# A change to a kernel

A Trainium2 kernel in raw Bass. Each change is traced through the code before it is run; then its result is given, and at the end why.

## The kernel

This version passes the check below.

~~~python
from contextlib import ExitStack
import concourse.bass as bass
from concourse import mybir
F32 = mybir.dt.float32
I32 = mybir.dt.int32
U32 = mybir.dt.uint32
ALU = mybir.AluOpType
ACT = mybir.ActivationFunctionType
P = 128
Q = 32
QUADS = P // Q
SLOTS = 32
GROUP = 4
BANKS = 2
EARLY = 24
EARLY_CHUNKS = EARLY // QUADS
def pair_place(f, g):
    if g < EARLY:
        return Q * (g // EARLY_CHUNKS) + f, g % EARLY_CHUNKS
    return Q * (g - EARLY) + f, EARLY_CHUNKS
def dlrm_tower(nc, dense, ids, tables, w1_dense, w1_pairs, w2, vectors, out):
    B, D = dense.shape
    F = len(tables) + 1
    LATE = F - EARLY
    TILES = B // P
    N1, N2 = w1_dense.shape[2], w2.shape[2]
    C1, C2 = N1 // P, N2 // P
    CHUNKS = EARLY_CHUNKS + 1
    GROUPS = [range(k, min(k + GROUP, F)) for k in range(0, F, GROUP)]
    NG = len(GROUPS)
    EARLY_GROUPS = EARLY // GROUP
    PAR = 2
    STEPS = TILES // PAR
    assert C1 == 4 and C2 == 2 and D == P and TILES % PAR == 0 and LATE <= QUADS and PAR * NG % BANKS == 0
    ids_rows = ids.rearrange("(p t) f -> p t f", t=TILES)
    dense_rows = dense.rearrange("(p t) d -> p t d", t=TILES)
    with ExitStack() as ctx:
        def sb(name, shape, dt=F32):
            return ctx.enter_context(nc.sbuf_tensor(name, shape, dt))
        def ps(name, shape):
            return ctx.enter_context(nc.psum_tensor(name, shape, F32))
        def sem(name):
            return ctx.enter_context(nc.semaphore(name))
        ids_sb = sb("ids_sb", [P, PAR, F - 1], I32)
        rows = sb("rows", [P, PAR, F, D])
        cols = sb("cols", [P, PAR, P, SLOTS])
        pairs = sb("pairs", [P, PAR, CHUNKS, P])
        identity = sb("identity", [P, P])
        w1d = sb("w1d", [P, 2, N1])
        w1ds = sb("w1ds", [P, N1])
        w1p = sb("w1p", [P, CHUNKS, N1])
        w2s = sb("w2s", [P, C1, N2])
        vec = sb("vec", [P, C1 + C2 + C2])
        h1 = sb("h1", [P, C1, P])
        h2 = sb("h2", [P, C2, P])
        y = sb("y", [1, B])
        b1, b2, w3 = vec[:, 0:C1], vec[:, C1:C1 + C2], vec[:, C1 + C2:C1 + 2 * C2]
        y_tiles = y[:, :].rearrange("o (q k i r) -> o i r k q", k=QUADS, i=STEPS, r=PAR)
        turned = ps("turned", [P, BANKS, GROUP, P])
        gram_early = ps("gram_early", [P, Q, SLOTS])
        gram_late = ps("gram_late", [P, 512])
        gram_late_v = gram_late[:, 0:Q * QUADS * LATE].rearrange("p (q k g) -> p q k g", q=Q, k=QUADS)
        H2, Y = slice(2 * P, 3 * P), slice(3 * P, 4 * P)
        layer_ps = ps("layer_ps", [P, 2, 4 * P])
        y_ps = layer_ps[0:1, 1, Y]
        def h1_ps(n):
            c = n % (C1 // 2)
            return layer_ps[:, n // (C1 // 2), c * P:(c + 1) * P]
        ids_landed = [sem(f"ids_landed{r}") for r in range(PAR)]
        dense_landed = [sem(f"dense_landed{r}") for r in range(PAR)]
        gathered = [[sem(f"gathered{r}_{k}") for k in range(NG)] for r in range(PAR)]
        w1d_landed = sem("w1d_landed")
        w1p_landed = sem("w1p_landed")
        w2_landed = sem("w2_landed")
        vec_landed = sem("vec_landed")
        identity_zeroed = sem("identity_zeroed")
        identity_ready = sem("identity_ready")
        pads_zeroed = sem("pads_zeroed")
        w1d_summed = sem("w1d_summed")
        group_turned = [sem(f"group_turned{b}") for b in range(BANKS)]
        group_copied = [sem(f"group_copied{b}") for b in range(BANKS)]
        early_done = sem("early_done")
        late_done = [sem(f"late_done{r}") for r in range(PAR)]
        early_moved = {e: sem(f"early_moved_{e}") for e in ("act", "dve")}
        late_moved = {e: sem(f"late_moved_{e}") for e in ("act", "dve")}
        h1_done = [sem(f"h1_done{r}") for r in range(PAR)]
        h1_relued = {e: sem(f"h1_relued_{e}") for e in ("act", "dve")}
        h2_done = sem("h2_done")
        h2_relued = {e: sem(f"h2_relued_{e}") for e in ("act", "dve")}
        y_done = sem("y_done")
        y_copied = sem("y_copied")
        y_stored = sem("y_stored")
        def bank(r, k):
            return (r * NG + k) % BANKS
        def uses(i, r, k, b):
            return i * (PAR * NG // BANKS) + (r * NG + k + BANKS - 1 - b) // BANKS
        block = ctx.enter_context(nc.Block())
        @block.sync
        def _(sp):
            with sp.Fori(0, STEPS) as i:
                for r in range(PAR):
                    sp.wait_ge(late_done[r], i)
                    sp.dma_start(ids_sb[:, r, :], ids_rows[:, i * PAR + r, :]).then_inc(ids_landed[r], 16)
                    sp.dma_start(rows[:, r, 0, :], dense_rows[:, i * PAR + r, :]).then_inc(dense_landed[r], 16)
            sp.wait_ge(y_copied, TILES)
            sp.dma_start(out.rearrange("b o -> o b"), y[:]).then_inc(y_stored, 16)
            sp.wait_ge(y_stored, 16)
        @block.gpsimd
        def _(pool):
            pool.memset(identity[:], 0.0).then_inc(identity_zeroed, 1)
            pool.wait_ge(identity_zeroed, 1)
            pool.affine_select(out=identity[:], in_=identity[:], compare_op=ALU.not_equal, fill=1.0, base=0,
                               pattern=[[-1, P]], channel_multiplier=1).then_inc(identity_ready, 1)
            with pool.Fori(0, STEPS) as i:
                for r in range(PAR):
                    pool.wait_ge(late_done[r], i)
                    pool.wait_ge(ids_landed[r], (i + 1) * 16)
                    pool.nop(nofuse=True)
                    for k in range(NG):
                        for f in GROUPS[k]:
                            if f == 0:
                                continue
                            index = ids_sb[:, r, f - 1:f].bitcast(U32)
                            pool.indirect_dma_start(
                                rows[:, r, f, :], None, tables[f - 1],
                                bass.IndirectOffsetOnAxis(ap=index, axis=0)).then_inc(gathered[r][k], 16)
        @block.tensor
        def _(pe):
            def transposes(i, r, k):
                b = bank(r, k)
                if k == 0:
                    pe.wait_ge(dense_landed[r], (i + 1) * 16)
                n_gathers = len(GROUPS[k]) - (k == 0)
                pe.wait_ge(gathered[r][k], (i + 1) * (16 * n_gathers))
                pe.wait_ge(group_copied[b], uses(i, r, k, b))
                for n, f in enumerate(GROUPS[k]):
                    last = pe.transpose(turned[:, b, n, :], rows[:, r, f, :], identity[:])
                last.then_inc(group_turned[b], 1)
            def gram_of_early(i, r):
                for b in range(BANKS):
                    pe.wait_ge(group_copied[b], uses(i, r, EARLY_GROUPS, b))
                for e in early_moved:
                    pe.wait_ge(early_moved[e], i * PAR + r)
                for q in range(Q):
                    for quad in range(QUADS):
                        c = cols[:, r, QUADS * q + quad, 0:EARLY]
                        last = pe.matmul(gram_early[Q * quad:Q * quad + EARLY, q, 0:EARLY], c, c,
                                         start=True, stop=True)
                last.then_inc(early_done, 1)
            def gram_of_late(i, r):
                for b in range(BANKS):
                    pe.wait_ge(group_copied[b], uses(i, r, NG, b))
                for e in late_moved:
                    pe.wait_ge(late_moved[e], i * PAR + r)
                four = cols[:, r, :, :].rearrange("d (q k) f -> d q k f", k=QUADS)
                for q in range(Q):
                    last = pe.matmul(gram_late[:, q * QUADS * LATE:(q + 1) * QUADS * LATE],
                                     four[:, q, :, :].rearrange("d k f -> d (k f)"), four[:, q, :, EARLY:F],
                                     start=True, stop=True)
                last.then_inc(late_done[r], 1)
            def layer1(i, r, late):
                if not late:
                    for e in early_moved:
                        pe.wait_ge(early_moved[e], i * PAR + (r + 1))
                    pe.wait_ge(y_copied, i * PAR + r)
                    dense_cols = cols[:, r, :, 0].rearrange("d (q k) -> d k q", k=QUADS)
                    for n in range(C1):
                        pe.matmul(h1_ps(n), w1ds[:, n * P:(n + 1) * P], dense_cols,
                                  start=(n % (C1 // 2) == 0), stop=False, skip_group_check=True)
                    for c in range(EARLY_CHUNKS):
                        for n in range(C1):
                            pe.matmul(h1_ps(n), w1p[:, c, n * P:(n + 1) * P], pairs[:, r, c, :],
                                      start=False, stop=False, skip_group_check=True)
                else:
                    for e in late_moved:
                        pe.wait_ge(late_moved[e], i * PAR + (r + 1))
                    rows_used_here = Q * LATE
                    for n in range(C1):
                        last = pe.matmul(h1_ps(n), w1p[0:rows_used_here, EARLY_CHUNKS, n * P:(n + 1) * P],
                                         pairs[0:rows_used_here, r, EARLY_CHUNKS, :],
                                         start=False, stop=True, skip_group_check=True)
                    last.then_inc(h1_done[r], 1)
            def layer2(i, r):
                for e in h1_relued:
                    pe.wait_ge(h1_relued[e], i * PAR + (r + 1))
                for m in range(C2):
                    for n in range(C1):
                        last = pe.matmul(layer_ps[:, m, H2], w2s[:, n, m * P:(m + 1) * P], h1[:, n, :],
                                         start=(n == 0), stop=(n == C1 - 1))
                last.then_inc(h2_done, 1)
            def layer3(i, r):
                for e in h2_relued:
                    pe.wait_ge(h2_relued[e], i * PAR + (r + 1))
                for m in range(C2):
                    last = pe.matmul(y_ps, w3[:, m:m + 1], h2[:, m, :], start=(m == 0), stop=(m == C2 - 1))
                last.then_inc(y_done, 1)
            pe.wait_ge(identity_ready, 1)
            pe.wait_ge(pads_zeroed, 1)
            pe.wait_ge(w1d_summed, 1)
            pe.wait_ge(w1p_landed, 16)
            pe.wait_ge(w2_landed, 16)
            pe.wait_ge(vec_landed, 16)
            with pe.Fori(0, STEPS) as i:
                for r in range(PAR):
                    for k in range(EARLY_GROUPS):
                        transposes(i, r, k)
                    gram_of_early(i, r)
                    for k in range(EARLY_GROUPS, NG):
                        transposes(i, r, k)
                    gram_of_late(i, r)
                    layer1(i, r, late=False)
                    layer1(i, r, late=True)
                    layer2(i, r)
                    layer3(i, r)
        def copy_group(eng, copy, i, r, k):
            b = bank(r, k)
            eng.wait_ge(group_turned[b], uses(i, r, k, b) + 1)
            if k < BANKS:
                eng.wait_ge(late_done[r], i)
                eng.wait_ge(h1_done[r], i)
            n = len(GROUPS[k])
            f0 = GROUPS[k][0]
            copy(cols[:, r, :, f0:f0 + n].rearrange("d b f -> d f b"),
                 turned[:, b, 0:n, :]).then_inc(group_copied[b], 1)
        def move_early(eng, copy, i, r, quads, moved):
            eng.wait_ge(early_done, i * PAR + (r + 1))
            eng.wait_ge(h1_done[r], i)
            for quad in quads:
                for j in range(QUADS):
                    last = copy(pairs[Q * j:Q * j + EARLY, r, 0:EARLY_CHUNKS, Q * quad:Q * quad + Q],
                                gram_early[Q * quad:Q * quad + EARLY, :, EARLY_CHUNKS * j:EARLY_CHUNKS * (j + 1)]
                                .rearrange("f q c -> f c q"))
            last.then_inc(moved, 1)
        def move_late(eng, copy, i, r, quads, moved):
            eng.wait_ge(late_done[r], i + 1)
            for quad in quads:
                for j in range(LATE):
                    last = copy(pairs[Q * j:Q * j + Q, r, EARLY_CHUNKS, Q * quad:Q * quad + Q],
                                gram_late_v[Q * quad:Q * quad + Q, :, quad, j])
            last.then_inc(moved, 1)
        @block.scalar
        def _(act):
            act.dma_start(w1d[:], w1_dense).then_inc(w1d_landed, 16)
            act.dma_start(vec[:], vectors).then_inc(vec_landed, 16)
            act.dma_start(w1p[:], w1_pairs).then_inc(w1p_landed, 16)
            act.dma_start(w2s[:], w2).then_inc(w2_landed, 16)
            act.wait_ge(vec_landed, 16)
            act.wait_ge(pads_zeroed, 1)
            with act.Fori(0, STEPS) as i:
                for r in range(PAR):
                    for k in range(EARLY_GROUPS):
                        if bank(r, k) == 1:
                            copy_group(act, act.copy, i, r, k)
                    move_early(act, act.copy, i, r, (0, 1), early_moved["act"])
                    for k in range(EARLY_GROUPS, NG):
                        if bank(r, k) == 1:
                            copy_group(act, act.copy, i, r, k)
                    move_late(act, act.copy, i, r, (0, 1), late_moved["act"])
                    act.wait_ge(h1_done[r], i + 1)
                    act.wait_ge(h2_done, i * PAR + r)
                    for n in range(C1 // 2):
                        last = act.activation(h1[:, n, :], h1_ps(n), ACT.Relu, bias=b1[:, n:n + 1])
                    last.then_inc(h1_relued["act"], 1)
                    act.wait_ge(h2_done, i * PAR + (r + 1))
                    act.wait_ge(y_done, i * PAR + r)
                    act.activation(h2[:, 0, :], layer_ps[:, 0, H2], ACT.Relu,
                                   bias=b2[:, 0:1]).then_inc(h2_relued["act"], 1)
        @block.vector
        def _(dve):
            dve.memset(cols[:, :, :, F:SLOTS], 0.0)
            dve.memset(pairs[:], 0.0).then_inc(pads_zeroed, 1)
            dve.wait_ge(w1d_landed, 16)
            dve.tensor_tensor(w1ds[:], w1d[:, 0, :], w1d[:, 1, :], ALU.add).then_inc(w1d_summed, 1)
            dve.wait_ge(vec_landed, 16)
            dve.wait_ge(pads_zeroed, 1)
            with dve.Fori(0, STEPS) as i:
                for r in range(PAR):
                    for k in range(EARLY_GROUPS):
                        if bank(r, k) == 0:
                            copy_group(dve, dve.tensor_copy, i, r, k)
                    move_early(dve, dve.tensor_copy, i, r, (2, 3), early_moved["dve"])
                    for k in range(EARLY_GROUPS, NG):
                        if bank(r, k) == 0:
                            copy_group(dve, dve.tensor_copy, i, r, k)
                    move_late(dve, dve.tensor_copy, i, r, (2, 3), late_moved["dve"])
                    dve.wait_ge(h1_done[r], i + 1)
                    dve.wait_ge(h2_done, i * PAR + r)
                    for n in range(C1 // 2, C1):
                        last = dve.tensor_scalar(h1[:, n, :], h1_ps(n), b1[:, n:n + 1], 0.0, ALU.add, ALU.max)
                    last.then_inc(h1_relued["dve"], 1)
                    dve.wait_ge(h2_done, i * PAR + (r + 1))
                    dve.wait_ge(y_done, i * PAR + r)
                    dve.tensor_scalar(h2[:, 1, :], layer_ps[:, 1, H2], b2[:, 1:2], 0.0, ALU.add,
                                      ALU.max).then_inc(h2_relued["dve"], 1)
                    dve.wait_ge(y_done, i * PAR + (r + 1))
                    dve.tensor_copy(y_tiles[:, i, r, :, :],
                                    y_ps.rearrange("o (k q) -> o k q", k=QUADS)).then_inc(y_copied, 1)
def kernel(**inputs):
    import numpy as np
    import concourse.bacc as bacc
    from concourse.bass_utils import run_bass_kernel_spmd
    a = {k: np.ascontiguousarray(v) for k, v in inputs.items()}
    dense, ids = a["r_dense_features"], a["ids"]
    tables = [a[f"tbl_{n}"] for n in range(ids.shape[1])]
    w1, w2, w3 = a["W_top1"], a["W_top2"], a["W_top3"]
    D, F, N1 = dense.shape[1], len(tables) + 1, w1.shape[1]
    w1_dense = np.ascontiguousarray(np.stack([w1[:D], w1[-D:]], axis=1))
    w1_pairs = np.zeros((P, EARLY_CHUNKS + 1, N1), w1.dtype)
    row = D
    for f in range(F):
        for g in range(f + 1, F):
            w1_pairs[pair_place(f, g)] = w1[row]
            row += 1
    arrays = {
        "dense": dense, "ids": ids,
        **{f"table{n}": t for n, t in enumerate(tables)},
        "w1_dense": w1_dense, "w1_pairs": w1_pairs,
        "w2": np.ascontiguousarray(w2.reshape(N1 // P, P, -1).transpose(1, 0, 2)),
        "vectors": np.concatenate([v.reshape(-1, P).T for v in (a["b_top1"], a["b_top2"], w3)], axis=1),
    }
    nc = bacc.Bacc("TRN2", target_bir_lowering=False, num_devices=1)
    ap = {k: nc.dram_tensor(k, v.shape, mybir.dt.from_np(v.dtype), kind="ExternalInput").ap()
          for k, v in arrays.items()}
    out = nc.dram_tensor("out", (dense.shape[0], 1), F32, kind="ExternalOutput").ap()
    dlrm_tower(nc, ap["dense"], ap["ids"], [ap[f"table{n}"] for n in range(len(tables))],
               ap["w1_dense"], ap["w1_pairs"], ap["w2"], ap["vectors"], out)
    arrays = {k: np.ascontiguousarray(v) for k, v in arrays.items()}
    return run_bass_kernel_spmd(nc, [arrays], core_ids=[0]).results[0]["out"]
~~~

## The check

Each version is built for the chip and then run in the instruction-level simulator with its race detector on. The run must end, and the outputs must be finite and agree with the reference within bounds. A version can fail by a data race, a semaphore race, a deadlock, NaN or inf, wrong values, a read of memory that it has not written, or a refusal by the build. The simulator fills memory that was never written with NaN and refuses most reads of bytes that still belong to an earlier tile.

## Change 1, to the kernel above

~~~diff
--- before.py
+++ after.py
@@ -12,26 +12,30 @@
 SLOTS = 32
 GROUP = 4
 BANKS = 2
-EARLY = 24
-EARLY_CHUNKS = EARLY // QUADS
+PASSES = ((0, 16), (16, 28))
+def chunks(g0, g1):
+    return (g1 - g0) // QUADS
 def pair_place(f, g):
-    if g < EARLY:
-        return Q * (g // EARLY_CHUNKS) + f, g % EARLY_CHUNKS
-    return Q * (g - EARLY) + f, EARLY_CHUNKS
+    chunk0 = 0
+    for g0, g1 in PASSES:
+        if g < g1:
+            return SLOTS * ((g - g0) // chunks(g0, g1)) + f, chunk0 + (g - g0) % chunks(g0, g1)
+        chunk0 += chunks(g0, g1)
 def dlrm_tower(nc, dense, ids, tables, w1_dense, w1_pairs, w2, vectors, out):
     B, D = dense.shape
     F = len(tables) + 1
-    LATE = F - EARLY
     TILES = B // P
     N1, N2 = w1_dense.shape[2], w2.shape[2]
     C1, C2 = N1 // P, N2 // P
-    CHUNKS = EARLY_CHUNKS + 1
+    FIRST, SECOND = PASSES
+    CF, CS = chunks(*FIRST), chunks(*SECOND)
+    WIDE = QUADS * (FIRST[1] - FIRST[0])
     GROUPS = [range(k, min(k + GROUP, F)) for k in range(0, F, GROUP)]
     NG = len(GROUPS)
-    EARLY_GROUPS = EARLY // GROUP
+    FIRST_GROUPS = FIRST[1] // GROUP
     PAR = 2
     STEPS = TILES // PAR
-    assert C1 == 4 and C2 == 2 and D == P and TILES % PAR == 0 and LATE <= QUADS and PAR * NG % BANKS == 0
+    assert C1 == 4 and C2 == 2 and D == P and TILES % PAR == 0 and PAR * NG % BANKS == 0
     ids_rows = ids.rearrange("(p t) f -> p t f", t=TILES)
     dense_rows = dense.rearrange("(p t) d -> p t d", t=TILES)
     with ExitStack() as ctx:
@@ -44,11 +48,11 @@
         ids_sb = sb("ids_sb", [P, PAR, F - 1], I32)
         rows = sb("rows", [P, PAR, F, D])
         cols = sb("cols", [P, PAR, P, SLOTS])
-        pairs = sb("pairs", [P, PAR, CHUNKS, P])
+        pairs = sb("pairs", [P, PAR, CF + CS, P])
         identity = sb("identity", [P, P])
         w1d = sb("w1d", [P, 2, N1])
         w1ds = sb("w1ds", [P, N1])
-        w1p = sb("w1p", [P, CHUNKS, N1])
+        w1p = sb("w1p", [P, CF + CS, N1])
         w2s = sb("w2s", [P, C1, N2])
         vec = sb("vec", [P, C1 + C2 + C2])
         h1 = sb("h1", [P, C1, P])
@@ -57,15 +61,11 @@
         b1, b2, w3 = vec[:, 0:C1], vec[:, C1:C1 + C2], vec[:, C1 + C2:C1 + 2 * C2]
         y_tiles = y[:, :].rearrange("o (q k i r) -> o i r k q", k=QUADS, i=STEPS, r=PAR)
         turned = ps("turned", [P, BANKS, GROUP, P])
-        gram_early = ps("gram_early", [P, Q, SLOTS])
-        gram_late = ps("gram_late", [P, 512])
-        gram_late_v = gram_late[:, 0:Q * QUADS * LATE].rearrange("p (q k g) -> p q k g", q=Q, k=QUADS)
-        H2, Y = slice(2 * P, 3 * P), slice(3 * P, 4 * P)
+        gram = ps("gram", [P, Q, WIDE])
         layer_ps = ps("layer_ps", [P, 2, 4 * P])
-        y_ps = layer_ps[0:1, 1, Y]
-        def h1_ps(n):
-            c = n % (C1 // 2)
-            return layer_ps[:, n // (C1 // 2), c * P:(c + 1) * P]
+        h1_ps = [layer_ps[:, n // 2, n % 2 * P:(n % 2 + 1) * P] for n in range(C1)]
+        h2_ps = [layer_ps[:, m, 2 * P:3 * P] for m in range(C2)]
+        y_ps = layer_ps[0:1, 1, 3 * P:4 * P]
         ids_landed = [sem(f"ids_landed{r}") for r in range(PAR)]
         dense_landed = [sem(f"dense_landed{r}") for r in range(PAR)]
         gathered = [[sem(f"gathered{r}_{k}") for k in range(NG)] for r in range(PAR)]
@@ -75,34 +75,37 @@
         vec_landed = sem("vec_landed")
         identity_zeroed = sem("identity_zeroed")
         identity_ready = sem("identity_ready")
-        pads_zeroed = sem("pads_zeroed")
+        cols_zeroed = sem("cols_zeroed")
         w1d_summed = sem("w1d_summed")
+        rows_free = [sem(f"rows_free{r}") for r in range(PAR)]
         group_turned = [sem(f"group_turned{b}") for b in range(BANKS)]
         group_copied = [sem(f"group_copied{b}") for b in range(BANKS)]
-        early_done = sem("early_done")
-        late_done = [sem(f"late_done{r}") for r in range(PAR)]
-        early_moved = {e: sem(f"early_moved_{e}") for e in ("act", "dve")}
-        late_moved = {e: sem(f"late_moved_{e}") for e in ("act", "dve")}
-        h1_done = [sem(f"h1_done{r}") for r in range(PAR)]
-        h1_relued = {e: sem(f"h1_relued_{e}") for e in ("act", "dve")}
-        h2_done = sem("h2_done")
-        h2_relued = {e: sem(f"h2_relued_{e}") for e in ("act", "dve")}
+        first_done = sem("first_done")
+        first_moved = [sem(f"first_moved_{e}") for e in ("act", "dve")]
+        second_done = [sem(f"second_done_half{h}") for h in range(2)]
+        second_moved = [sem(f"second_moved_{e}") for e in ("act", "dve")]
+        layers_free = sem("layers_free")
+        h1_done = [sem(f"h1_done_{e}") for e in ("act", "dve")]
+        h1_relued = [sem(f"h1_relued_{e}") for e in ("act", "dve")]
+        h2_done = [sem(f"h2_done_{e}") for e in ("act", "dve")]
+        h2_relued = [sem(f"h2_relued_{e}") for e in ("act", "dve")]
         y_done = sem("y_done")
-        y_copied = sem("y_copied")
         y_stored = sem("y_stored")
         def bank(r, k):
             return (r * NG + k) % BANKS
         def uses(i, r, k, b):
             return i * (PAR * NG // BANKS) + (r * NG + k + BANKS - 1 - b) // BANKS
+        def tile_count(i, r):
+            return i * PAR + (r + 1)
         block = ctx.enter_context(nc.Block())
         @block.sync
         def _(sp):
             with sp.Fori(0, STEPS) as i:
                 for r in range(PAR):
-                    sp.wait_ge(late_done[r], i)
+                    sp.wait_ge(rows_free[r], i + 1)
                     sp.dma_start(ids_sb[:, r, :], ids_rows[:, i * PAR + r, :]).then_inc(ids_landed[r], 16)
                     sp.dma_start(rows[:, r, 0, :], dense_rows[:, i * PAR + r, :]).then_inc(dense_landed[r], 16)
-            sp.wait_ge(y_copied, TILES)
+            sp.wait_ge(layers_free, TILES + 1)
             sp.dma_start(out.rearrange("b o -> o b"), y[:]).then_inc(y_stored, 16)
             sp.wait_ge(y_stored, 16)
         @block.gpsimd
@@ -113,17 +116,16 @@
                                pattern=[[-1, P]], channel_multiplier=1).then_inc(identity_ready, 1)
             with pool.Fori(0, STEPS) as i:
                 for r in range(PAR):
-                    pool.wait_ge(late_done[r], i)
+                    pool.wait_ge(rows_free[r], i + 1)
                     pool.wait_ge(ids_landed[r], (i + 1) * 16)
                     pool.nop(nofuse=True)
                     for k in range(NG):
                         for f in GROUPS[k]:
-                            if f == 0:
-                                continue
-                            index = ids_sb[:, r, f - 1:f].bitcast(U32)
-                            pool.indirect_dma_start(
-                                rows[:, r, f, :], None, tables[f - 1],
-                                bass.IndirectOffsetOnAxis(ap=index, axis=0)).then_inc(gathered[r][k], 16)
+                            if f > 0:
+                                pool.indirect_dma_start(
+                                    rows[:, r, f, :], None, tables[f - 1], bass.IndirectOffsetOnAxis(
+                                        ap=ids_sb[:, r, f - 1:f].bitcast(U32), axis=0)
+                                ).then_inc(gathered[r][k], 16)
         @block.tensor
         def _(pe):
             def transposes(i, r, k):
@@ -132,169 +134,141 @@
                     pe.wait_ge(dense_landed[r], (i + 1) * 16)
                 n_gathers = len(GROUPS[k]) - (k == 0)
                 pe.wait_ge(gathered[r][k], (i + 1) * (16 * n_gathers))
-                pe.wait_ge(group_copied[b], uses(i, r, k, b))
+                if k >= BANKS:
+                    pe.wait_ge(group_copied[b], uses(i, r, k, b))
                 for n, f in enumerate(GROUPS[k]):
                     last = pe.transpose(turned[:, b, n, :], rows[:, r, f, :], identity[:])
                 last.then_inc(group_turned[b], 1)
-            def gram_of_early(i, r):
-                for b in range(BANKS):
-                    pe.wait_ge(group_copied[b], uses(i, r, EARLY_GROUPS, b))
-                for e in early_moved:
-                    pe.wait_ge(early_moved[e], i * PAR + r)
-                for q in range(Q):
-                    for quad in range(QUADS):
-                        c = cols[:, r, QUADS * q + quad, 0:EARLY]
-                        last = pe.matmul(gram_early[Q * quad:Q * quad + EARLY, q, 0:EARLY], c, c,
-                                         start=True, stop=True)
-                last.then_inc(early_done, 1)
-            def gram_of_late(i, r):
-                for b in range(BANKS):
-                    pe.wait_ge(group_copied[b], uses(i, r, NG, b))
-                for e in late_moved:
-                    pe.wait_ge(late_moved[e], i * PAR + r)
-                four = cols[:, r, :, :].rearrange("d (q k) f -> d q k f", k=QUADS)
-                for q in range(Q):
-                    last = pe.matmul(gram_late[:, q * QUADS * LATE:(q + 1) * QUADS * LATE],
-                                     four[:, q, :, :].rearrange("d k f -> d (k f)"), four[:, q, :, EARLY:F],
-                                     start=True, stop=True)
-                last.then_inc(late_done[r], 1)
-            def layer1(i, r, late):
-                if not late:
-                    for e in early_moved:
-                        pe.wait_ge(early_moved[e], i * PAR + (r + 1))
-                    pe.wait_ge(y_copied, i * PAR + r)
-                    dense_cols = cols[:, r, :, 0].rearrange("d (q k) -> d k q", k=QUADS)
+            def gram_of(r, q, g0, g1):
+                four = cols[:, r, QUADS * q:QUADS * (q + 1), :]
+                return pe.matmul(gram[:, q, 0:QUADS * (g1 - g0)], four.rearrange("d k f -> d (k f)"),
+                                 four[:, :, g0:g1], start=True, stop=True)
+            def layer1(r, n, weights, rhs, start, stop):
+                return pe.matmul(h1_ps[n], weights[:, n * P:(n + 1) * P], rhs,
+                                 start=start and n % 2 == 0, stop=stop, skip_group_check=True)
+            pe.wait_ge(identity_ready, 1)
+            with pe.Fori(0, STEPS) as i:
+                for r in range(PAR):
+                    for k in range(FIRST_GROUPS):
+                        transposes(i, r, k)
+                    for b in range(BANKS):
+                        pe.wait_ge(group_copied[b], uses(i, r, FIRST_GROUPS, b))
+                    for q in range(Q):
+                        last = gram_of(r, q, *FIRST)
+                    last.then_inc(first_done, 1)
+                    transposes(i, r, FIRST_GROUPS)
+                    pe.wait_ge(w1d_summed, 1)
+                    pe.wait_ge(w1p_landed, 16)
+                    pe.wait_ge(layers_free, tile_count(i, r))
                     for n in range(C1):
-                        pe.matmul(h1_ps(n), w1ds[:, n * P:(n + 1) * P], dense_cols,
-                                  start=(n % (C1 // 2) == 0), stop=False, skip_group_check=True)
-                    for c in range(EARLY_CHUNKS):
+                        layer1(r, n, w1ds, cols[:, r, :, 0].rearrange("d (q k) -> d k q", k=QUADS), True, False)
+                    for moved in first_moved:
+                        pe.wait_ge(moved, tile_count(i, r))
+                    for c in range(CF):
                         for n in range(C1):
-                            pe.matmul(h1_ps(n), w1p[:, c, n * P:(n + 1) * P], pairs[:, r, c, :],
-                                      start=False, stop=False, skip_group_check=True)
-                else:
-                    for e in late_moved:
-                        pe.wait_ge(late_moved[e], i * PAR + (r + 1))
-                    rows_used_here = Q * LATE
-                    for n in range(C1):
-                        last = pe.matmul(h1_ps(n), w1p[0:rows_used_here, EARLY_CHUNKS, n * P:(n + 1) * P],
-                                         pairs[0:rows_used_here, r, EARLY_CHUNKS, :],
-                                         start=False, stop=True, skip_group_check=True)
-                    last.then_inc(h1_done[r], 1)
-            def layer2(i, r):
-                for e in h1_relued:
-                    pe.wait_ge(h1_relued[e], i * PAR + (r + 1))
-                for m in range(C2):
-                    for n in range(C1):
-                        last = pe.matmul(layer_ps[:, m, H2], w2s[:, n, m * P:(m + 1) * P], h1[:, n, :],
-                                         start=(n == 0), stop=(n == C1 - 1))
-                last.then_inc(h2_done, 1)
-            def layer3(i, r):
-                for e in h2_relued:
-                    pe.wait_ge(h2_relued[e], i * PAR + (r + 1))
-                for m in range(C2):
-                    last = pe.matmul(y_ps, w3[:, m:m + 1], h2[:, m, :], start=(m == 0), stop=(m == C2 - 1))
-                last.then_inc(y_done, 1)
-            pe.wait_ge(identity_ready, 1)
-            pe.wait_ge(pads_zeroed, 1)
-            pe.wait_ge(w1d_summed, 1)
-            pe.wait_ge(w1p_landed, 16)
-            pe.wait_ge(w2_landed, 16)
-            pe.wait_ge(vec_landed, 16)
-            with pe.Fori(0, STEPS) as i:
-                for r in range(PAR):
-                    for k in range(EARLY_GROUPS):
+                            layer1(r, n, w1p[:, c, :], pairs[:, r, c, :], False, False)
+                    for k in range(FIRST_GROUPS + 1, NG):
                         transposes(i, r, k)
-                    gram_of_early(i, r)
-                    for k in range(EARLY_GROUPS, NG):
-                        transposes(i, r, k)
-                    gram_of_late(i, r)
-                    layer1(i, r, late=False)
-                    layer1(i, r, late=True)
-                    layer2(i, r)
-                    layer3(i, r)
+                    for b in range(BANKS):
+                        pe.wait_ge(group_copied[b], uses(i, r, NG, b))
+                    for half in range(2):
+                        for q in range(half * Q // 2, (half + 1) * Q // 2):
+                            last = gram_of(r, q, *SECOND)
+                            if q == 0:
+                                last.then_inc(rows_free[r], 1)
+                        last.then_inc(second_done[half], 1)
+                    for moved in second_moved:
+                        pe.wait_ge(moved, tile_count(i, r))
+                    for c in range(CF, CF + CS):
+                        for n in range(C1):
+                            last = layer1(r, n, w1p[:, c, :], pairs[:, r, c, :], False, c == CF + CS - 1)
+                            if c == CF + CS - 1 and n % 2 == 1:
+                                last.then_inc(h1_done[n // 2], 1)
+                    pe.wait_ge(w2_landed, 16)
+                    for e in range(2):
+                        pe.wait_ge(h1_relued[e], tile_count(i, r))
+                        for m in range(C2):
+                            for n in range(2 * e, 2 * e + 2):
+                                last = pe.matmul(h2_ps[m], w2s[:, n, m * P:(m + 1) * P], h1[:, n, :],
+                                                 start=(n == 0), stop=(n == C1 - 1))
+                            if e == 1:
+                                last.then_inc(h2_done[m], 1)
+                    pe.wait_ge(vec_landed, 16)
+                    for m in range(C2):
+                        pe.wait_ge(h2_relued[m], tile_count(i, r))
+                        last = pe.matmul(y_ps, w3[:, m:m + 1], h2[:, m, :], start=(m == 0), stop=(m == C2 - 1))
+                    last.then_inc(y_done, 1)
         def copy_group(eng, copy, i, r, k):
             b = bank(r, k)
             eng.wait_ge(group_turned[b], uses(i, r, k, b) + 1)
-            if k < BANKS:
-                eng.wait_ge(late_done[r], i)
-                eng.wait_ge(h1_done[r], i)
-            n = len(GROUPS[k])
-            f0 = GROUPS[k][0]
+            if k >= FIRST_GROUPS:
+                eng.wait_ge(first_done, tile_count(i, r))
+            f0, n = GROUPS[k][0], len(GROUPS[k])
             copy(cols[:, r, :, f0:f0 + n].rearrange("d b f -> d f b"),
                  turned[:, b, 0:n, :]).then_inc(group_copied[b], 1)
-        def move_early(eng, copy, i, r, quads, moved):
-            eng.wait_ge(early_done, i * PAR + (r + 1))
-            eng.wait_ge(h1_done[r], i)
+        def move(copy, r, quads, q0, q1, g0, g1, c0):
+            nc_ = chunks(g0, g1)
             for quad in quads:
                 for j in range(QUADS):
-                    last = copy(pairs[Q * j:Q * j + EARLY, r, 0:EARLY_CHUNKS, Q * quad:Q * quad + Q],
-                                gram_early[Q * quad:Q * quad + EARLY, :, EARLY_CHUNKS * j:EARLY_CHUNKS * (j + 1)]
-                                .rearrange("f q c -> f c q"))
-            last.then_inc(moved, 1)
-        def move_late(eng, copy, i, r, quads, moved):
-            eng.wait_ge(late_done[r], i + 1)
-            for quad in quads:
-                for j in range(LATE):
-                    last = copy(pairs[Q * j:Q * j + Q, r, EARLY_CHUNKS, Q * quad:Q * quad + Q],
-                                gram_late_v[Q * quad:Q * quad + Q, :, quad, j])
-            last.then_inc(moved, 1)
+                    g = quad * (g1 - g0) + nc_ * j
+                    last = copy(pairs[Q * j:Q * (j + 1), r, c0:c0 + nc_, Q * quad + q0:Q * quad + q1],
+                                gram[Q * quad:Q * (quad + 1), q0:q1, g:g + nc_].rearrange("f q c -> f c q"))
+            return last
+        def regroup(eng, copy, i, r, e):
+            quads = (2 * e, 2 * e + 1)
+            for k in range(FIRST_GROUPS):
+                if bank(r, k) == e:
+                    copy_group(eng, copy, i, r, k)
+            eng.wait_ge(first_done, tile_count(i, r))
+            move(copy, r, quads, 0, Q, *FIRST, 0).then_inc(first_moved[e], 1)
+            for k in range(FIRST_GROUPS, NG):
+                if bank(r, k) == e:
+                    copy_group(eng, copy, i, r, k)
+            for half in range(2):
+                eng.wait_ge(second_done[half], tile_count(i, r))
+                last = move(copy, r, quads, half * Q // 2, (half + 1) * Q // 2, *SECOND, CF)
+            last.then_inc(second_moved[e], 1)
         @block.scalar
         def _(act):
             act.dma_start(w1d[:], w1_dense).then_inc(w1d_landed, 16)
+            act.dma_start(w1p[:], w1_pairs).then_inc(w1p_landed, 16)
             act.dma_start(vec[:], vectors).then_inc(vec_landed, 16)
-            act.dma_start(w1p[:], w1_pairs).then_inc(w1p_landed, 16)
             act.dma_start(w2s[:], w2).then_inc(w2_landed, 16)
             act.wait_ge(vec_landed, 16)
-            act.wait_ge(pads_zeroed, 1)
+            act.wait_ge(cols_zeroed, PAR)
             with act.Fori(0, STEPS) as i:
                 for r in range(PAR):
-                    for k in range(EARLY_GROUPS):
-                        if bank(r, k) == 1:
-                            copy_group(act, act.copy, i, r, k)
-                    move_early(act, act.copy, i, r, (0, 1), early_moved["act"])
-                    for k in range(EARLY_GROUPS, NG):
-                        if bank(r, k) == 1:
-                            copy_group(act, act.copy, i, r, k)
-                    move_late(act, act.copy, i, r, (0, 1), late_moved["act"])
-                    act.wait_ge(h1_done[r], i + 1)
-                    act.wait_ge(h2_done, i * PAR + r)
-                    for n in range(C1 // 2):
-                        last = act.activation(h1[:, n, :], h1_ps(n), ACT.Relu, bias=b1[:, n:n + 1])
-                    last.then_inc(h1_relued["act"], 1)
-                    act.wait_ge(h2_done, i * PAR + (r + 1))
-                    act.wait_ge(y_done, i * PAR + r)
-                    act.activation(h2[:, 0, :], layer_ps[:, 0, H2], ACT.Relu,
-                                   bias=b2[:, 0:1]).then_inc(h2_relued["act"], 1)
+                    regroup(act, act.copy, i, r, 0)
+                    act.wait_ge(h1_done[0], tile_count(i, r))
+                    for n in range(2):
+                        last = act.activation(h1[:, n, :], h1_ps[n], ACT.Relu, bias=b1[:, n:n + 1])
+                    last.then_inc(h1_relued[0], 1)
+                    act.wait_ge(h2_done[0], tile_count(i, r))
+                    act.activation(h2[:, 0, :], h2_ps[0], ACT.Relu, bias=b2[:, 0:1]).then_inc(h2_relued[0], 1)
         @block.vector
         def _(dve):
-            dve.memset(cols[:, :, :, F:SLOTS], 0.0)
-            dve.memset(pairs[:], 0.0).then_inc(pads_zeroed, 1)
+            dve.memset(y[:], 0.0).then_inc(layers_free, 1)
+            for r in range(PAR):
+                dve.memset(ids_sb[:, r, :], 0).then_inc(rows_free[r], 1)
+            for r in range(PAR):
+                dve.memset(cols[:, r], 0.0).then_inc(cols_zeroed, 1)
             dve.wait_ge(w1d_landed, 16)
             dve.tensor_tensor(w1ds[:], w1d[:, 0, :], w1d[:, 1, :], ALU.add).then_inc(w1d_summed, 1)
             dve.wait_ge(vec_landed, 16)
-            dve.wait_ge(pads_zeroed, 1)
+            dve.wait_ge(cols_zeroed, PAR)
             with dve.Fori(0, STEPS) as i:
                 for r in range(PAR):
-                    for k in range(EARLY_GROUPS):
-                        if bank(r, k) == 0:
-                            copy_group(dve, dve.tensor_copy, i, r, k)
-                    move_early(dve, dve.tensor_copy, i, r, (2, 3), early_moved["dve"])
-                    for k in range(EARLY_GROUPS, NG):
-                        if bank(r, k) == 0:
-                            copy_group(dve, dve.tensor_copy, i, r, k)
-                    move_late(dve, dve.tensor_copy, i, r, (2, 3), late_moved["dve"])
-                    dve.wait_ge(h1_done[r], i + 1)
-                    dve.wait_ge(h2_done, i * PAR + r)
-                    for n in range(C1 // 2, C1):
-                        last = dve.tensor_scalar(h1[:, n, :], h1_ps(n), b1[:, n:n + 1], 0.0, ALU.add, ALU.max)
-                    last.then_inc(h1_relued["dve"], 1)
-                    dve.wait_ge(h2_done, i * PAR + (r + 1))
-                    dve.wait_ge(y_done, i * PAR + r)
-                    dve.tensor_scalar(h2[:, 1, :], layer_ps[:, 1, H2], b2[:, 1:2], 0.0, ALU.add,
-                                      ALU.max).then_inc(h2_relued["dve"], 1)
-                    dve.wait_ge(y_done, i * PAR + (r + 1))
+                    regroup(dve, dve.tensor_copy, i, r, 1)
+                    dve.wait_ge(h1_done[1], tile_count(i, r))
+                    for n in range(2, C1):
+                        last = dve.tensor_scalar(h1[:, n, :], h1_ps[n], b1[:, n:n + 1], 0.0, ALU.add, ALU.max)
+                    last.then_inc(h1_relued[1], 1)
+                    dve.wait_ge(h2_done[1], tile_count(i, r))
+                    dve.tensor_scalar(h2[:, 1, :], h2_ps[1], b2[:, 1:2], 0.0, ALU.add,
+                                      ALU.max).then_inc(h2_relued[1], 1)
+                    dve.wait_ge(y_done, tile_count(i, r))
                     dve.tensor_copy(y_tiles[:, i, r, :, :],
-                                    y_ps.rearrange("o (k q) -> o k q", k=QUADS)).then_inc(y_copied, 1)
+                                    y_ps.rearrange("o (k q) -> o k q", k=QUADS)).then_inc(layers_free, 1)
 def kernel(**inputs):
     import numpy as np
     import concourse.bacc as bacc
@@ -305,7 +279,7 @@
     w1, w2, w3 = a["W_top1"], a["W_top2"], a["W_top3"]
     D, F, N1 = dense.shape[1], len(tables) + 1, w1.shape[1]
     w1_dense = np.ascontiguousarray(np.stack([w1[:D], w1[-D:]], axis=1))
-    w1_pairs = np.zeros((P, EARLY_CHUNKS + 1, N1), w1.dtype)
+    w1_pairs = np.zeros((P, sum(chunks(*p) for p in PASSES), N1), w1.dtype)
     row = D
     for f in range(F):
         for g in range(f + 1, F):
~~~

### Trace

1. Hunks in order.
 - Constants: `EARLY` becomes `PASSES = ((0, 16), (16, 28))`; `pair_place` is rewritten.
 - Shapes: CF=4, CS=3, WIDE=64; `pairs` and `w1p` get 7 chunks.
 - PSUM: one `gram` [P,32,64] replaces two tensors; `h1_ps`, `h2_ps`, `y_ps` become views of `layer_ps`.
 - Semaphores: `rows_free`, `layers_free`, per-half `second_done`, per-engine `h1_done` and `h2_done`; `y_copied` and `late_done` go.
 - SP and Pool wait on `rows_free`, SP's store on `layers_free`.
 - PE: both grams use one form, `rows_free` is raised at q=0, and layers 2 and 3 wait per engine.
 - ACT and DVE: shared `regroup`; ACT takes bank 0, DVE bank 1. The memset of `pairs` goes; memsets of `y`, `ids_sb` and all of `cols` appear.
 - Host: `w1_pairs` gets 7 chunks.

2. Weight placement. F is not printed; the old assert and gram width bound it to 25–28, and 27 is used here. g=15 gives partition 96+f, chunk 3. g=16 gives f, chunk 4; g=26 gives 96+f, chunk 5. Every f is below 32 and no two pairs share a place. Places with f>=g keep zero weight.

3. Gram shapes. The stationary operand is four batch columns by 32 slots, 128 columns, all inside `cols`. The moving operand is 4x16=64 or 4x12=48 columns, the output 256 B or less. Bank edges fall every 8 values of q, so no matmul crosses one. `move` reads column `quad * (g1 - g0) + nc_ * j`, the diagonal block. PSUM is turned 2 banks, gram 4, layer_ps 2: exactly 8.

4. Does the first gram read unwritten slots? It loads all 32 while only 0–15 are fresh. `dve.memset(cols[:, r], 0.0)` covers them, and both engines pass `cols_zeroed` before the copies PE waits for. On later trips slots 16–26 hold old finite values that meet zero weights. `pairs` loses its memset, but j=0..3 by 32 partitions, both passes, and quads 0–1 (ACT) with 2–3 (DVE) write every element before PE reads it.

5. The `turned` ring, NG=7. At i=0, r=0, k=2 waits for `uses`=1, the copy of k=0. At r=1, k=0 lies in bank 1 and has no wait. The previous tile ended its groups with `uses(i, r, NG, b)`: 4 for bank 0 and 3 for bank 1, every copy of that tile. Trip i=1, r=0, starts at 7 and 7, which tile 1's end reached. Any later tile follows the same arithmetic, so the missing wait is covered.

6. Overwriting `cols`, `pairs`, `h1` and `h2`. The removed waits were `late_done` and `h1_done` in the copies. `group_turned` for the new tile is raised by a PE transpose issued after the older tile's matmuls, and the Trainium skill's tensor engine page says matmuls start and complete in program order. Thus older reads are over. Copies from k=4 also wait `first_done`, which covers the first gram's read of all slots.

7. `gram` reuse. Both `first_moved` semaphores precede the second gram; both `second_moved` precede the next first gram. Half 0 is q 0–15, gram banks 0–1; half 1 is banks 2–3. Moves of half 0 therefore run beside PE writes to other banks. ACT and DVE share banks but read partitions 0–63 and 64–127, different quadrants.

8. Progress and counts. `rows_free[r]` starts at 1 and SP and Pool wait for i+1. PE raises it after that tile's transposes and gathers. `layers_free` is 1 after the `y` memset; tile 0 needs 1, tile 1 needs 2, raised by DVE's output copy of tile 0. SP's store needs TILES+1. PE issues transposes k=4 before it waits for `first_moved`, and the copiers move before copying k=4, so no cycle is seen.

9. Layer 1 flags. In each layer_ps bank only the even n starts; the odd n finds cleared bits and overwrites. `h1_done[0]` follows n=1, after which PE writes only bank 1 while ACT reads bank 0.

10. Layer 2, tile 0. Question: may PE touch bank 1 while DVE reads it? `h1_ps[2]` and `h1_ps[3]` lie in `layer_ps[:, 1, 0:256]`; DVE reads them after `h1_done[1]` and then raises `h1_relued[1]`. PE at e=0 waits only `pe.wait_ge(h1_relued[0], 1)`, ACT's semaphore, and then runs m=0 and m=1. The m=1 matmuls write `h2_ps[1]`, `layer_ps[:, 1, 256:384]`: the same 2 KiB bank and all four quadrants. The wait on `h1_relued[1]` comes only at e=1. Columns differ, but no semaphore separates PE's write from DVE's two reads. The old `layer2` waited for both engines first.

11. Can something else order these? PE's preceding waits are `second_moved`, `w2_landed` and `h1_relued[0]`; all of DVE's contributions to them precede its ReLU. `h1_done[1]` runs the other way. The pair is unordered on every trip. The Trainium skill's PSUM page states that a TensorE write and a VectorE read in one bank and quadrant collide even on disjoint columns.

12. Layer 3 repeats this: m=0 waits `h2_relued[0]` and writes `y_ps`, partition 0 of bank 1, while DVE may still read `h2_ps[1]` there. The m=1 wait comes too late for that first write.

13. Remaining places. `h2_done[0]` lets ACT read bank 0 while PE writes bank 1, which is clean. The next layer 1 waits `layers_free`, after DVE's last read of `y_ps`. The `y` memset and output copies are linked through `layers_free`, PE and `y_done`.

14. Weighing. Arithmetic, coverage and progress hold. The layer 2 conflict is met first, in tile 0, with the layer 3 one behind it. Bytes are disjoint, so values could survive if only addresses were compared; since a bank conflict counts as a race, the forecast is a data race on layer_ps bank 1.

Verdict before the run: it fails with a data race (chance of passing: 24 in 100).

### Result

The version failed with a data race.

~~~text
PsumBankConflict: PSUM bank conflict (core 0): PE WRITE(layer_ps) and the earlier DVE READ(layer_ps) both use PSUM bank 7, partitions 0-31, and nothing orders them: the earlier instruction is DVE instruction #35 and engine PE is only synchronized with DVE instructions through #33.
Prior Instruction I-818 : DVE TensorScalarPtr out=[dt.float32@h1_set+384:[[512, 128], [1, 128]]] in=[dt.float32@layer_ps_set+640:[[1024, 128], [1, 128]], dt.float32@vec_set+3:[[8, 128], [1, 1]], 0] op0=AluOpType.add reverse0=False op1=AluOpType.max reverse1=False apply_transpose=False is_tensor_scalar_addr=False is_scalar_tensor_tensor=False is_tensor_tensor_scan=False negate_second_output=False  update:S[h1_relued_dve]++1
Current Instruction I-451 :  PE Matmult out=[dt.float32@layer_ps_set+768:[[1024, 128], [1, 128]]] in=[dt.float32@h1_set:[[512, 128], [1, 128]], dt.float32@w2s_set+128:[[1024, 128], [1, 128]]] start_tensor_calc=True stop_tensor_calc=False tile_size=(128, 128) tile_position=(0, 0) 
~~~

## Trying a fix

Step 10 found this fault. `Current Instruction I-451` writes `layer_ps_set+768`, which is `h2_ps[1]`, with `w2s_set+128`, so m=1, n=0. `I-818` is DVE #35 reading `layer_ps_set+640`, `h1_ps[3]`, in the same bank 7. PE is synchronized only through #33. Step 12's layer 3 slip needs mending too.

~~~diff
--- before.py
+++ after.py
@@ -66,5 +66,5 @@
         h1_ps = [layer_ps[:, n // 2, n % 2 * P:(n % 2 + 1) * P] for n in range(C1)]
         h2_ps = [layer_ps[:, m, 2 * P:3 * P] for m in range(C2)]
-        y_ps = layer_ps[0:1, 1, 3 * P:4 * P]
+        y_ps = layer_ps[0:1, 0, 3 * P:4 * P]
         ids_landed = [sem(f"ids_landed{r}") for r in range(PAR)]
         dense_landed = [sem(f"dense_landed{r}") for r in range(PAR)]
@@ -186,12 +186,11 @@
                                 last.then_inc(h1_done[n // 2], 1)
                     pe.wait_ge(w2_landed, 16)
-                    for e in range(2):
-                        pe.wait_ge(h1_relued[e], tile_count(i, r))
-                        for m in range(C2):
-                            for n in range(2 * e, 2 * e + 2):
-                                last = pe.matmul(h2_ps[m], w2s[:, n, m * P:(m + 1) * P], h1[:, n, :],
-                                                 start=(n == 0), stop=(n == C1 - 1))
-                            if e == 1:
-                                last.then_inc(h2_done[m], 1)
+                    for m in range(C2):
+                        for n in range(C1):
+                            if m == 0 and n % 2 == 0:
+                                pe.wait_ge(h1_relued[n // 2], tile_count(i, r))
+                            last = pe.matmul(h2_ps[m], w2s[:, n, m * P:(m + 1) * P], h1[:, n, :],
+                                             start=(n == 0), stop=(n == C1 - 1))
+                        last.then_inc(h2_done[m], 1)
                     pe.wait_ge(vec_landed, 16)
                     for m in range(C2):
~~~

After `h1_relued[0]`, PE writes only `h2_ps[0]`, in the bank ACT has finished reading. Every m=1 write follows `h1_relued[1]`. With `y_ps` in that first bank too, layer 3's m=0 write needs only `h2_relued[0]`. The columns 384 to 511 there are free, and the next layer 1 still waits for `layers_free`. Semaphore counts stay the same. The remaining risk is a later fault, in the gram halves or the counts, that this stop hid. Chance of passing: 88 in 100.

The patched version passed the check.

The run confirms that the two hunks together pass; the patched version was not run on a chip. The layer 2 hunk cures the reported conflict. It gives up the overlap of the m=1 matmuls for n=0 and 1 with DVE's ReLU. No run tested the `y_ps` hunk alone, so it is not proven by itself. Layer 3 could instead be mended by waiting for both `h2_relued` semaphores before m=0.

## Why change 1 failed

The rule is per bank and quadrant, as the Trainium skill's PSUM page states: disjoint columns do not separate a TensorE write from a VectorE read. Before the change `layer2` and `layer3` waited for both engines' ReLUs before their first matmul.

By that page a chip would also be harmed when the accesses overlap in time: `PSUM_COLLISION`, with wrong data for the reader.

The trace in hindsight. Step 10 decided it, and the message confirms it with the second of DVE's two reads, n=3. Step 11 closed the other ordering paths, which agrees with the message. The bank count in step 3 (2+4+2=8) fits the reported bank.

Step 12's second hazard follows from the printed code, but no run reported it. The patched version no longer has it, since `y_ps` moved to the first bank of `layer_ps`. F=27 in step 2 is an assumption within the stated bounds and does not affect the fault.

Step 6's list of removed waits is incomplete. `move_early` also lost its wait on `h1_done[r]`, and the ReLUs lost their waits on the previous tile's `h2_done` and `y_done`. The same program-order argument covers these: `first_done`, `h1_done` and `h2_done` of the new tile are raised by matmuls that PE issues after the older tile's matmuls.

To carry over. When one wait on several engines is split into per-engine waits, list every PSUM bank the PE writes after each partial wait and check that the engine not yet waited for has no pending read or write in that bank and quadrant, even at other columns.
